# A change to a kernel

A Trainium2 kernel in raw Bass. Each change is traced through the code before it is run; then its result is given, and at the end why.

## The inputs

From the reference program:

~~~python
kernel_name = 'mk_conv_preact_d4_conv_nhwc128_r2_472845'
~~~

The reference program's inputs, by name, type and shape:

~~~text
x: float32 [1, 192, 192, 64]
L0_conv_mask: float32 [1, 192, 192]
L0_conv_ln1_w: float32 [64]
L0_conv_ln1_b: float32 [64]
L0_conv_Wl: float32 [64, 64]
L0_conv_Wr: float32 [64, 64]
L0_conv_Wlg: float32 [64, 64]
L0_conv_Wrg: float32 [64, 64]
L0_conv_Wog: float32 [64, 64]
L0_conv_ln2_w: float32 [64]
L0_conv_ln2_b: float32 [64]
L0_conv_Wout: float32 [64, 64]
L1_conv_mask: float32 [1, 192, 192]
L1_conv_ln_in_w: float32 [64]
L1_conv_ln_in_b: float32 [64]
L1_conv_w_a_p: float32 [64, 64]
L1_conv_b_a_p: float32 [64]
L1_conv_w_a_g: float32 [64, 64]
L1_conv_b_a_g: float32 [64]
L1_conv_w_b_p: float32 [64, 64]
L1_conv_b_b_p: float32 [64]
L1_conv_w_b_g: float32 [64, 64]
L1_conv_b_b_g: float32 [64]
L1_conv_w_g: float32 [64, 64]
L1_conv_b_g: float32 [64]
L1_conv_ln_out_w: float32 [64]
L1_conv_ln_out_b: float32 [64]
L1_conv_w_o: float32 [64, 64]
L1_conv_b_o: float32 [64]
L2_conv_norm_a: float32 [64]
L2_conv_norm_b: float32 [64]
L2_conv_Wl: float32 [64, 64]
L2_conv_bl: float32 [64]
L2_conv_Wr: float32 [64, 64]
L2_conv_br: float32 [64]
L2_conv_Wlg: float32 [64, 64]
L2_conv_blg: float32 [64]
L2_conv_Wrg: float32 [64, 64]
L2_conv_brg: float32 [64]
L2_conv_Wog: float32 [64, 64]
L2_conv_bog: float32 [64]
L2_conv_on_a: float32 [64]
L2_conv_on_b: float32 [64]
L2_conv_Wo: float32 [64, 64]
L2_conv_bo: float32 [64]
L3_conv_mask: bool [1, 192]
L3_conv_W_lr: float32 [64, 256]
L3_conv_W_gate: float32 [64, 64]
L3_conv_ln_w: float32 [64]
L3_conv_ln_b: float32 [64]
L3_conv_W_out: float32 [64, 64]
~~~

## The kernel

This version passes the check below. Parts that the changes do not touch are left out, as marked.

~~~python
from contextlib import ExitStack
import concourse.bass as bass
from concourse import mybir
F32 = mybir.dt.float32
BF16 = mybir.dt.bfloat16
U8 = mybir.dt.uint8
ALU = mybir.AluOpType
ACT = mybir.ActivationFunctionType
P = 128
C = 64
N = 192
HALF = N // 2
ROWS = 2
TILE = ROWS * N
TILES = HALF // ROWS
TAIL = N - P
COLS = 3 * C
RING = 4
TURNS = TILES // RING
PAIRS = RING // 2
PIECES = 6
SUBS = ROWS * TILES
GROUP = 4
GROUPS = C // GROUP
CHUNKS = TILE // P
LAYERS = 4
GN_EPS = 1e-5
LN_EPS = 1e-5
LN_W, LN_B, GATE_B, LN2_W, LN2_B, OUT_B, NCOL = 0, 1, 2, 3, 4, 5, 6
K_CENTRE, K_GROUP, K_IDENT, K_SEL, NCONST = 0, 128, 256, 384, 386
HAS_LN = (True, True, True, False)
IN_PARTS = (False, True, True, True)
HAS_MASK = (True, True, False, True)
GATE_FIRST = (True, False, True, False)
T_SCALE = (1.0, 1.0, 1.0 / N, 1.0)
def build_triangle_layers(nc, x_in, params, consts, mask3_k, mask3_row, x_out):
    scratch = nc.dram_tensor("x_scratch", [TILES, P, TILE], F32).ap()
    gate_dram = nc.dram_tensor("gate_scratch", [TILES, P, TILE], F32).ap()
    t_f32 = nc.dram_tensor("t_scratch", [C, N * N], F32).ap()
    t_bf16 = nc.dram_tensor("t_scratch_bf16", [C, N * N], BF16).ap()
    with ExitStack() as ctx:
        def sb(name, shape, dt=F32):
            return ctx.enter_context(nc.sbuf_tensor(name, shape, dt))
        def sem(name):
            return ctx.enter_context(nc.semaphore(name))
        def sems(name, n=RING):
            return [sem(f"{name}{i}") for i in range(n)]
# ... lines 48 to 56 left out
        act_out = sb("act_out", [P, 2, TILE])
# ... lines 58 to 68 left out
        out_bias = sb("out_bias", [P, 2])
        mask = sb("mask", [P, 2, N])
        mask_k8 = sb("mask_k8", [P, 2], U8)
        mask_k = sb("mask_k", [P, 2])
        mask_row8 = sb("mask_row8", [P, N], U8)
        k = sb("k", [P, NCONST])
        centre_bf = sb("centre_bf", [P, P], BF16)
        w_centre = sb("w_centre", [P, P])
        half_col = sb("half_col", [P, 2 * CHUNKS])
# ... lines 78 to 83 left out
        ps = ctx.enter_context(nc.psum_tensor("ps", [P, 8, 512], F32))
# ... lines 85 to 88 left out
        k_centre = k[:, K_CENTRE:K_CENTRE + P]
        k_group = k[:, K_GROUP:K_GROUP + P]
        k_ident = k[:, K_IDENT:K_IDENT + P]
        k_sel = k[:, K_SEL:K_SEL + 2]
        gn_mean, gn_dev, gn_q, gn_ve, gn_a, gn_b, gn_cb = (gn[:, i:i + 1] for i in range(7))
        x_loaded = sems("x_loaded", PIECES)
        in_loaded, gate_stored = sems("in_loaded"), sems("gate_stored")
        t_loaded, res_loaded, gate_loaded, new_stored = (
            sems(name, PAIRS) for name in ("t_loaded", "res_loaded", "gate_loaded", "new_stored"))
        planes_stored = sems("planes_stored", 2)
        consts_loaded, params_loaded, turned_stored = sem("consts_loaded"), sem("params_loaded"), sem("turned_stored")
        consts_ready, shift_ready, bias_mm, params_chain, params_ready = (
            sem("consts_ready"), sem("shift_ready"), sem("bias_mm"), sem("params_chain"), sem("params_ready"))
        mask_ready = sem("mask_ready")
        stats_done, gn_dve, gn_pe, gn_pool = sem("stats_done"), sem("gn_dve"), sem("gn_pe"), sem("gn_pool")
        a_z, a_cen, a_sq, a_var, a_ve, a_rstd, a_rb, a_bc, a_xn = (
            sem("a_" + s) for s in ("z", "cen", "sq", "var", "ve", "rstd", "rb", "bc", "xn"))
        a_hi, a_lo = sem("a_hi"), sem("a_lo")
        a_gate_mm, a_gate, a_proj, a_sig, a_masked, a_free = (
            sem("a_" + s) for s in ("gate_mm", "gate", "proj", "sig", "masked", "free"))
        b1_mm, b1_main, b1_tail = sem("b1_mm"), sem("b1_main"), sem("b1_tail")
        b2_z, b2_cen, b2_sq, b2_var, b2_std, b2_rstd, b2_rb, b2_bc, b2_zn = (
            sem("b2_" + s) for s in ("z", "cen", "sq", "var", "std", "rstd", "rb", "bc", "zn"))
        b2_aff, b2_val, b2_out, b2_gated, b2_new, b2_stat, b2_turned = (
            sem("b2_" + s) for s in ("aff", "val", "out", "gated", "new", "stat", "turned"))
        def x_src(l):
            return x_in if l == 0 else scratch
        def x_dst(l):
            return x_out if l == LAYERS - 1 else scratch
        def lr_view(l):
            flat = lr[:, :].bitcast(BF16)[:, 0:COLS * N] if l == 0 else lr[:, :]
            return flat.rearrange("p (c r) -> p c r", r=N)
        turned = lr[:, 0:N * HALF].rearrange("p (j i) -> p j i", i=HALF)
        x_all = lr[:, COLS * N // 2:].rearrange("p (t f) -> p t f", f=TILE)
        def t_dram(l):
            return t_bf16 if l == 0 else t_f32
        def t_tiles(l, n):
            return t_dram(l).rearrange("c (h t f) -> h c t f", h=2, f=TILE)[:, :, bass.ds(n, 2), :]
        def two_tiles(dram, n):
            return dram.rearrange("t p f -> p t f")[:, bass.ds(n, 2), :]
        def t_slots(l, s, count=1):
            if l == 0:
                return in_ring[:, s:s + count, :].bitcast(BF16)[:, :, 0:TILE]
            return in_ring[:, s:s + count, :]
        def plane_out(l, g):
            main = in_ring[:, 2 * g:2 * g + 2, :].rearrange("p a b -> p (a b)")
            tail = cen[:, g, :]
            if l == 0:
                main, tail = main.bitcast(BF16)[:, 0:GROUP * N], tail.bitcast(BF16)[:, 0:2 * N]
            return main.rearrange("p (d q) -> p d q", q=N), tail.rearrange("p (d q) -> p d q", q=N)
        def in_count(l):
            return 16 * TURNS * (l - 1)
        n_params = [4 + HAS_LN[l] + (1 if l < 2 else (2 if HAS_MASK[l] else 0)) for l in range(LAYERS)]
        def params_count(l):
            return 16 * sum(n_params[:l + 1])
        def gated_before(l):
            return sum(TILES for m in range(l) if not GATE_FIRST[m])
        def val_before(l):
            return sum(TILES for m in range(l) if GATE_FIRST[m])
        def parts_before(l):
            return sum(TILES for m in range(l) if IN_PARTS[m])
        def masked_before(l):
            return sum(SUBS for m in range(l) if HAS_MASK[m])
        def slot_free(eng, semaphore, value):
            if not (isinstance(value, int) and value <= 0):
                eng.wait_ge(semaphore, value)
        def over_tiles(eng, step, reach=RING):
            last = TURNS - reach // RING
            for s in range(RING):
                step(s, 0, s, TILES - 1 - s)
            with eng.Fori(1, last) as i:
                for s in range(RING):
                    step(i * RING + s, i, s, reach)
            for n in range(last * RING, TILES):
                step(n, n // RING, n % RING, TILES - 1 - n)
        block = ctx.enter_context(nc.Block())
        @block.sync
        def _(sp):
            sp.dma_start(k[:, :], consts).then_inc(consts_loaded, 16)
            def load_params(l):
                pr = params[l]
# ... lines 170 to 174 left out
                sp.dma_start(cols[:, l % 2, :], pr["cols"]).then_inc(params_loaded, 16)
                if "mask" in pr:
                    sp.dma_start(mask[:, :, :], pr["mask"]).then_inc(params_loaded, 16)
                elif HAS_MASK[l]:
                    sp.dma_start(mask_k8[:, :], mask3_k).then_inc(params_loaded, 16)
                    sp.dma_start(mask_row8[:, :], mask3_row).then_inc(params_loaded, 16)
# ... lines 181 to 184 left out
            def phase_a(l):
                src, used = x_src(l), (a_z if HAS_LN[l] else a_xn)
                lead = RING if HAS_LN[l] else 1
                def load(n, s):
                    sp.dma_start(in_ring[:, s, :], src[n, :, :]).then_inc(in_loaded[s], 16)
                def step(n, i, s, ahead):
                    if l and ahead >= RING + lead:
                        sp.wait_ge(used, l * TILES + n + lead + 1)
                        load(n + lead + RING, (s + lead) % RING)
                    sp.wait_ge(a_gate, l * TILES + n + 1)
                    sp.dma_start(gate_dram[n, :, :], gate_ring[:, s, :]).then_inc(gate_stored[s], 16)
                if l:
                    for n in range(RING):
                        load(n, n)
                    for n in range(lead):
                        sp.wait_ge(used, l * TILES + n + 1)
                        load(RING + n, n)
                over_tiles(sp, step, 2 * RING)
            def phase_b1(l):
                dram = t_dram(l).rearrange("(g d) (i j) -> g i d j", d=GROUP, j=N)
                for g in range(GROUPS):
                    main, tail = plane_out(l, g % 2)
                    sp.wait_ge(b1_main, l * GROUPS + g + 1)
                    sp.dma_start(dram[g, 0:P, :, :], main).then_inc(planes_stored[g % 2], 16)
                    sp.wait_ge(b1_tail, l * GROUPS + g + 1)
                    for e in range(2):
                        sp.dma_start(dram[g, P:N, e::2, :], tail[TAIL * e:TAIL * e + TAIL, :, :])\
                            .then_inc(planes_stored[g % 2], 16)
            def phase_b2(l):
                src, dst = x_src(l), x_dst(l)
                for s in range(2):
                    sp.wait_ge(planes_stored[s], (l + 1) * 48 * (GROUPS // 2))
                for s in range(RING):
                    sp.wait_ge(gate_stored[s], (l + 1) * 16 * TURNS)
                def load_t(n, s):
                    for h in range(2):
                        sp.dma_start(t_slots(l, s, 2)[C * h:C * h + C, :, :], t_tiles(l, n)[h, :, :, :])\
                            .then_inc(t_loaded[s // 2], 16)
                def load_gate(n, s):
                    sp.dma_start(gate_ring[:, s:s + 2, :], two_tiles(gate_dram, n)).then_inc(gate_loaded[s // 2], 16)
                def load_res(n, s):
                    sp.dma_start(res_ring[:, s:s + 2, :], two_tiles(src, n)).then_inc(res_loaded[s // 2], 16)
                def gate_used(n):
                    if GATE_FIRST[l]:
                        sp.wait_ge(b2_val, val_before(l) + n + 1)
                    else:
                        sp.wait_ge(b2_gated, gated_before(l) + n + 1)
                for n in range(0, RING, 2):
                    load_t(n, n)
                    load_gate(n, n)
                    load_res(n, n)
                for n in range(0, RING, 2):
                    sp.wait_ge(b2_z, l * TILES + n + 2)
                    load_t(RING + n, n)
                def step(n, i, s, ahead):
                    if s % 2 == 0:
                        return
                    if ahead >= 2 * RING:
                        sp.wait_ge(b2_z, l * TILES + n + RING + 1)
                        load_t(n - 1 + 2 * RING, s - 1)
                    if ahead >= RING:
                        gate_used(n)
                        load_gate(n - 1 + RING, s - 1)
                    sp.wait_ge(b2_new, l * TILES + n + 1)
                    if l != 1:
                        sp.dma_start(two_tiles(dst, n - 1), new_ring[:, s - 1:s + 1, :]).then_inc(new_stored[s // 2], 16)
                    if ahead >= RING:
                        load_res(n - 1 + RING, s - 1)
                over_tiles(sp, step, 2 * RING)
                if l == 1:
                    sp.wait_ge(b2_turned, TILES)
                    for h in range(2):
                        for h2 in range(2):
                            for r in range(ROWS):
                                s_ap = turned[C * h:C * h + C, h2 * HALF + r:(h2 + 1) * HALF:ROWS, :]
                                d_ap = scratch.rearrange("t (h c) (r h2 i) -> h h2 r c t i", h=2, r=ROWS, h2=2)
                                sp.dma_start(d_ap[h2, h, r, :, :, :], s_ap).then_inc(turned_stored, 16)
                    sp.wait_ge(turned_stored, 16 * 8)
                else:
                    stores = sum(1 for m in range(l + 1) if m != 1)
                    for s in range(PAIRS):
                        sp.wait_ge(new_stored[s], stores * 16 * TURNS)
            for l in range(LAYERS):
                phase_a(l)
                sp.wait_ge(a_free, (l + 1) * SUBS + 2)
                if l + 1 < LAYERS:
                    load_params(l + 1)
# ... lines 272 to 274 left out
        def _(pe):
            def params_biases(l):
                pe.wait_ge(params_loaded, params_count(l))
                pe.wait_ge(shift_ready, l + 1)
                if HAS_LN[l]:
                    nc.tensor.matmul(ps[:, 7, 0:512], shift_w[:, :], w_proj, start=True, stop=True)
                nc.tensor.matmul(ps[:, 6, 400:401], w_gate[:, :], shift_col[:, :], start=True, stop=True)
                nc.tensor.matmul(ps[:, 6, 402:403], w_out[:, :], cols[:, l % 2, LN2_B:LN2_B + 1],
                                 start=True, stop=True).then_inc(bias_mm, 1)
            def group_norm(l):
                pe.wait_ge(gn_dve, 7 * l + 1)
                nc.tensor.matmul(ps[:, 6, 0:1], k_group, mv[:, 0:1], start=True, stop=True).then_inc(gn_pe, 1)
                pe.wait_ge(gn_dve, 7 * l + 4)
                nc.tensor.matmul(ps[:, 6, 2:3], k_group, gn_q, start=True, stop=True).then_inc(gn_pe, 1)
                pe.wait_ge(gn_dve, 7 * l + 6)
                nc.tensor.matmul(ps[:, 6, 4:5], k_centre, gn_b, start=True, stop=True).then_inc(gn_pe, 1)
            def phase_a(l):
                base = l * TILES
                ln = HAS_LN[l]
                pe.wait_ge(gn_dve, 7 * (l + 1))
                pe.wait_ge(params_ready, l + 1)
                passes = ((0, 0), (1, 0), (0, 1)) if IN_PARTS[l] else ((0, 0),)
                def moving(part, s):
                    return xn_parts[:, s % 2, part, :] if IN_PARTS[l] else val[:, s % 2, :]
                def gate_weights(part):
                    return w_gate_parts[:, part, :] if IN_PARTS[l] else w_gate[:, :]
                def proj_weights(part, h):
                    return w_parts[:, part, h, :] if IN_PARTS[l] else w_whole[:, h, :]
                def centre(n, i, s):
                    if l:
                        pe.wait_ge(in_loaded[s], in_count(l) + 16 * (i + 1))
                    slot_free(pe, a_sq, base + n - 1)
                    x = in_ring[:, s, :] if l else x_all[:, n, :]
                    nc.tensor.matmul(ps[:, s % 2, 0:TILE], w_centre[:, :], x, start=True, stop=True).then_inc(a_z, 1)
                def variance(n, s):
                    pe.wait_ge(a_sq, base + n + 1)
                    slot_free(pe, a_xn, base + n - 1)
                    for j in range(CHUNKS):
                        mm = nc.tensor.matmul(ps[:, 2, TILE + 2 * j:TILE + 2 * j + 2],
                                              sq[:, s % 2, P * j:P * j + P], k_sel, start=True, stop=True)
                    mm.then_inc(a_var, 1)
                def spread(n, s, newest):
                    pe.wait_ge(a_rb, base + n + 1)
                    pe.wait_ge(a_ve, base + newest + 1)
                    for j in range(CHUNKS):
                        mm = nc.tensor.transpose(ps[:, 2, P * j:P * j + P], rb[:, s % 2, P * j:P * j + P], k_ident)
                    mm.then_inc(a_bc, 1)
                def gate(n, s):
                    if IN_PARTS[l]:
                        pe.wait_ge(a_lo, parts_before(l) + n + 1)
                    else:
                        pe.wait_ge(a_hi, base + n + 1)
                    slot_free(pe, a_gate, base + n)
                    for w, x in passes:
                        mm = nc.tensor.matmul(ps[:, 3, 0:TILE], gate_weights(w), moving(x, s),
                                              start=(w, x) == passes[0], stop=(w, x) == passes[-1])
                    mm.then_inc(a_gate_mm, 1)
                def project(n, s, r):
                    m = ROWS * n + r
                    pe.wait_ge(a_free, l * SUBS + m + 1)
                    banks = [ps[:, 4 + 2 * r + h, 0:2 * COLS].rearrange("p (v c) -> p v c", v=2) for h in range(2)]
                    for w, x in passes:
# ... lines 337 to 341 left out
                    for w, x in passes:
                        start, stop = (w, x) == passes[0], (w, x) == passes[-1]
                        for h in range(2):
                            for e in range(2):
                                mm = nc.tensor.matmul(banks[h][TAIL * e:TAIL * e + TAIL, :, P:COLS],
                                                      moving(x, s)[:, N * r + P:N * r + N],
                                                      proj_weights(w, h)[:, 2 * P + P * e:3 * P + P * e],
                                                      start=start, stop=stop, skip_group_check=True)
                    mm.then_inc(a_proj, 1)
                def step(n, i, s, ahead):
                    gate(n, s)
                    project(n, s, 0)
                    if ln and ahead >= 1:
                        spread(n + 1, (s + 1) % RING, n + min(ahead, 2))
                    if ln and ahead >= 4:
                        centre(n + 4, i + 1, s)
                    project(n, s, 1)
                    if ln and ahead >= 3:
                        variance(n + 3, (s + 3) % RING)
# ... lines 361 to 369 left out
            def phase_b1(l):
                v = lr_view(l)
                pe.wait_ge(a_free, (l + 1) * SUBS + 2)
                def main_lr(d):
                    return v[:, d, :], v[:, C + d, :]
                def tail_lr(d):
                    e = d % 2
                    return (v[TAIL * e:TAIL * e + TAIL, 2 * C + d // 2, :],
                            v[TAIL * e:TAIL * e + TAIL, 2 * C + C // 2 + d // 2, :])
                for g in range(GROUPS):
# ... lines 380 to 382 left out
                    if g >= 2:
                        pe.wait_ge(b1_main, l * GROUPS + g - 1)
                        pe.wait_ge(b1_tail, l * GROUPS + g - 1)
                    for part, first in ((main_lr, True), (tail_lr, False)):
                        for pair in range(2):
                            q = slice(N * pair, N * pair + N)
                            start, stop = first and pair == 0, not first and pair == 1
                            even, odd = GROUP * g + 2 * pair, GROUP * g + 2 * pair + 1
                            for e, d in enumerate((even, odd)):
                                left, right = part(d)
                                nc.tensor.matmul(ps[:, b + e, q], left[:, 0:P], right, start=start, stop=stop,
                                                 skip_group_check=True)
                            for e, d in enumerate((even, odd)):
                                left, right = part(d)
                                mm = nc.tensor.matmul(ps[TAIL * e:TAIL * e + TAIL, b + 2, q], left[:, P:N], right,
                                                      start=start, stop=stop, skip_group_check=True)
                    mm.then_inc(b1_mm, 1)
            def phase_b2(l):
                base = l * TILES
                w_c = centre_bf[:, :] if l == 0 else k_centre
                def centre(n, i, s):
                    pe.wait_ge(t_loaded[s // 2], 32 * (l * TURNS + i + 1))
                    slot_free(pe, b2_sq, base + n - 1)
                    nc.tensor.matmul(ps[:, s % 2, 0:TILE], w_c, t_slots(l, s)[:, 0, :], start=True, stop=True).then_inc(b2_z, 1)
                def variance(n, s):
                    pe.wait_ge(b2_sq, base + n + 1)
                    slot_free(pe, b2_std, base + n - 1)
                    for j in range(CHUNKS):
                        mm = nc.tensor.matmul(ps[:, 6 + s % 2, 2 * j:2 * j + 2],
                                              sq[:, s % 2, P * j:P * j + P], k_sel, start=True, stop=True)
                    mm.then_inc(b2_var, 1)
                def spread(n, s):
                    pe.wait_ge(b2_rb, base + n + 1)
                    slot_free(pe, b2_zn, base + n - 1)
                    for j in range(CHUNKS):
                        mm = nc.tensor.transpose(ps[:, 2 + s % 2, P * j:P * j + P], rb[:, s % 2, P * j:P * j + P],
                                                 k_ident)
                    mm.then_inc(b2_bc, 1)
                def out(n, s):
                    if GATE_FIRST[l]:
                        pe.wait_ge(b2_val, val_before(l) + n + 1)
                    else:
                        pe.wait_ge(b2_zn, base + n + 1)
                    if GATE_FIRST[l]:
                        slot_free(pe, b2_new, base + n - 1)
                    else:
                        slot_free(pe, b2_gated, gated_before(l) + n - 1)
                    nc.tensor.matmul(ps[:, 4 + s % 2, 0:TILE], w_out_s[:, l % 2, :],
                                     (val if GATE_FIRST[l] else xn)[:, s % 2, :], start=True, stop=True)\
                        .then_inc(b2_out, 1)
                lead = 0 if GATE_FIRST[l] else 1
                def step(n, i, s, ahead):
                    if ahead >= 3:
                        variance(n + 3, (s + 3) % RING)
                    if ahead >= 4:
                        centre(n + 4, i + 1, s)
                    if ahead >= 2:
                        spread(n + 2, (s + 2) % RING)
                    if ahead >= lead:
                        out(n + lead, (s + lead) % RING)
                if l + 1 < LAYERS:
                    pe.wait_ge(params_ready, l + 2)
                for n in range(4):
                    centre(n, 0, n)
                for n in range(3):
                    variance(n, n)
                for n in range(2):
                    spread(n, n)
                if lead:
                    out(0, 0)
                over_tiles(pe, step)
            pe.wait_ge(consts_ready, 1)
            params_biases(0)
            group_norm(0)
            for l in range(LAYERS):
                phase_a(l)
                phase_b1(l)
                phase_b2(l)
                if l + 1 < LAYERS:
                    group_norm(l + 1)
        @block.scalar
        def _(act):
            def phase_a(l):
                base = l * TILES
                ln = HAS_LN[l]
                act.wait_ge(gn_dve, 7 * (l + 1))
                act.wait_ge(params_ready, l + 1)
                def centred(n, s):
                    act.wait_ge(a_z, base + n + 1)
                    slot_free(act, a_xn, base + n - RING + 1)
                    slot_free(act, a_var, base + n - 1)
                    nc.scalar.activation(cen[:, s, :], ps[:, s % 2, 0:TILE], ACT.Identity, bias=gn_cb)\
                        .then_inc(a_cen, 1)
                    nc.scalar.activation(sq[:, s % 2, :], ps[:, s % 2, 0:TILE], ACT.Square, bias=gn_cb)\
                        .then_inc(a_sq, 1)
                def spread(n, s):
                    act.wait_ge(a_rstd, base + n + 1)
                    slot_free(act, a_bc, base + n - 1)
                    nc.scalar.activation(rb[:, s % 2, :].rearrange("p (a c) -> p a c", c=C),
                                         rstd[:, s % 2, :].rearrange("p (a o) -> p a o", o=1)
                                         .broadcast_to([P, 2 * CHUNKS, C]), ACT.Copy).then_inc(a_rb, 1)
                def plain(n, i, s):
                    act.wait_ge(in_loaded[s], in_count(l) + 16 * (i + 1))
                    slot_free(act, a_lo, parts_before(l) + n - 1)
                    nc.scalar.activation(xn[:, s % 2, :], in_ring[:, s, :], ACT.Identity, bias=gn_b, scale=gn_a)\
                        .then_inc(a_xn, 1)
                def gate(n, i, s):
                    act.wait_ge(a_gate_mm, base + n + 1)
                    slot_free(act, gate_stored[s], 16 * (l * TURNS + i))
                    nc.scalar.activation(gate_ring[:, s, :], ps[:, 3, 0:TILE], ACT.Sigmoid, bias=gate_bias[:, 0:1])\
                        .then_inc(a_gate, 1)
                def sigmoids(n, s, r):
                    m = ROWS * n + r
                    act.wait_ge(a_proj, l * SUBS + m + 1)
                    act.wait_ge(a_free, l * SUBS + m + 1)
                    nc.scalar.activation(act_out[:, r, :].rearrange("p (h c) -> p h c", h=2),
                                         ps[:, 4 + 2 * r:6 + 2 * r, COLS:2 * COLS], ACT.Sigmoid).then_inc(a_sig, 1)
                def high(n, s):
                    act.wait_ge(a_xn, base + n + 1)
                    slot_free(act, a_proj, l * SUBS + ROWS * (n - 1))
                    out = xn_parts[:, s % 2, 0, :] if IN_PARTS[l] else val[:, s % 2, :]
                    nc.scalar.activation(out, xn[:, s % 2, :], ACT.Copy, bias=1.0 if ln else 0.0).then_inc(a_hi, 1)
                def step(n, i, s, ahead):
                    gate(n, i, s)
                    if not ln and ahead >= 1:
                        plain(n + 1, i + (s + 1) // RING, (s + 1) % RING)
                    if ln and ahead >= 2:
                        spread(n + 2, (s + 2) % RING)
                    sigmoids(n, s, 0)
                    if ahead >= 1:
                        high(n + 1, (s + 1) % RING)
                    if ln and ahead >= 4:
                        centred(n + 4, s)
                    sigmoids(n, s, 1)
                if ln:
                    centred(0, 0)
                    centred(1, 1)
                    spread(0, 0)
                    centred(2, 2)
                    spread(1, 1)
                    centred(3, 3)
                    high(0, 0)
                else:
                    plain(0, 0, 0)
                    high(0, 0)
                over_tiles(act, step)
            def phase_b1(l):
                for g in range(GROUPS):
                    main, _ = plane_out(l, g % 2)
                    act.wait_ge(b1_mm, l * GROUPS + g + 1)
                    if g >= 2:
                        act.wait_ge(planes_stored[g % 2], 48 * (l * (GROUPS // 2) + g // 2))
                    b = 3 * (g % 2)
                    nc.scalar.activation(main.rearrange("p (a e) q -> p e a q", e=2),
                                         ps[:, b:b + 2, 0:2 * N].rearrange("p e (a q) -> p e a q", q=N),
                                         ACT.Copy).then_inc(b1_main, 1)
            def phase_b2(l):
                base = l * TILES
                def centred(n, s):
                    act.wait_ge(b2_z, base + n + 1)
                    slot_free(act, b2_zn, base + n - RING + 1)
                    slot_free(act, b2_var, base + n - 1)
                    nc.scalar.activation(cen[:, s, :], ps[:, s % 2, 0:TILE], ACT.Copy, scale=T_SCALE[l])\
                        .then_inc(b2_cen, 1)
                    nc.scalar.activation(sq[:, s % 2, :], ps[:, s % 2, 0:TILE], ACT.Square, scale=T_SCALE[l])\
                        .then_inc(b2_sq, 1)
                def deviation(n, s):
                    act.wait_ge(b2_var, base + n + 1)
                    slot_free(act, b2_rstd, base + n - 1)
                    nc.scalar.activation(ve[:, s % 2, :], ps[:, 6 + s % 2, 0:2 * CHUNKS], ACT.Sqrt,
                                         bias=eps_col[:, :]).then_inc(b2_std, 1)
                def spread(n, s):
                    act.wait_ge(b2_rstd, base + n + 1)
                    slot_free(act, b2_bc, base + n - 1)
                    nc.scalar.activation(rb[:, s % 2, :].rearrange("p (a c) -> p a c", c=C),
                                         rstd[:, s % 2, :].rearrange("p (a o) -> p a o", o=1)
                                         .broadcast_to([P, 2 * CHUNKS, C]), ACT.Copy).then_inc(b2_rb, 1)
                def affine(n, s):
                    act.wait_ge(b2_zn, base + n + 1)
                    slot_free(act, b2_val, val_before(l) + n - 1)
                    nc.scalar.activation(act_out[:, s % 2, :], xn[:, s % 2, :], ACT.Identity,
                                         bias=cols[:, l % 2, LN2_B:LN2_B + 1],
                                         scale=cols[:, l % 2, LN2_W:LN2_W + 1]).then_inc(b2_aff, 1)
                def turn(n, s):
                    act.wait_ge(b2_new, base + n + 1)
                    nc.scalar.activation(turned[:, :, bass.ds(ROWS * n, ROWS)].rearrange("p j i -> p i j"),
                                         new_ring[:, s, :].rearrange("p (r j) -> p r j", r=ROWS),
                                         ACT.Copy).then_inc(b2_turned, 1)
                def step(n, i, s, ahead):
                    if ahead >= 2:
                        spread(n + 2, (s + 2) % RING)
                    if GATE_FIRST[l] and ahead >= 1:
                        affine(n + 1, (s + 1) % RING)
                    if ahead >= 3:
                        deviation(n + 3, (s + 3) % RING)
                    if l == 1 and not (isinstance(n, int) and n == 0):
                        turn(n - 1, (s - 1) % RING)
                    if ahead >= 4:
                        centred(n + 4, s)
                for n in range(4):
                    centred(n, n)
                    if n:
                        deviation(n - 1, n - 1)
                    if n >= 2:
                        spread(n - 2, n - 2)
                if GATE_FIRST[l]:
                    affine(0, 0)
                over_tiles(act, step)
                if l == 1:
                    turn(TILES - 1, RING - 1)
# ... lines 593 to 597 left out
        def _(dve):
# ... lines 599 to 602 left out
            nc.vector.memset(eps_col[:, :], LN_EPS)
            nc.vector.tensor_copy(centre_bf[:, :], k_centre).then_inc(consts_ready, 1)
            chain = [0]
            def params_scaled(l):
                c = cols[:, l % 2, :]
                def link(ins):
                    chain[0] += 1
                    ins.then_inc(params_chain, 1)
                    dve.wait_ge(params_chain, chain[0])
                dve.wait_ge(params_loaded, params_count(l))
# ... lines 613 to 631 left out
                if IN_PARTS[l]:
                    if not IN_PARTS[l - 1]:
                        for h in range(2):
                            nc.vector.memset(w_parts[C - C * h:2 * C - C * h, :, h, :], 0.0)
# ... lines 636 to 640 left out
                    link(nc.vector.tensor_tensor(w_gate_parts[:, 1, :], w_gate[:, :], w_gate_parts[:, 0, :],
                                                 ALU.subtract))
                if HAS_MASK[l] and l >= 2:
                    nc.vector.tensor_copy(mask_k[:, :], mask_k8[:, :]).then_inc(mask_ready, 1)
                    dve.wait_ge(mask_ready, 1)
                    for t in range(2):
                        nc.vector.tensor_scalar(mask[:, t, :], mask_row8[:, :], mask_k[:, t:t + 1], None, ALU.mult)
                if GATE_FIRST[l]:
                    nc.vector.tensor_copy(out_bias[:, l % 2:l % 2 + 1], c[:, OUT_B:OUT_B + 1])
                    nc.vector.tensor_copy(w_out_s[:, l % 2, :], w_out[:, :]).then_inc(params_ready, 1)
                else:
                    nc.vector.tensor_tensor(out_bias[:, l % 2:l % 2 + 1], ps[:, 6, 402:403], c[:, OUT_B:OUT_B + 1], ALU.add)
                    nc.vector.tensor_scalar(w_out_s[:, l % 2, :], w_out[:, :], c[:, LN2_W:LN2_W + 1], None,
                                            ALU.mult).then_inc(params_ready, 1)
            def group_norm(l):
                b = 7 * l
                dve.wait_ge(stats_done, (l + 1) * TILES)
                nc.vector.bn_aggr(mv[:, :], stats[:, :, :].rearrange("p t s -> p (t s)")).then_inc(gn_dve, 1)
                dve.wait_ge(gn_pe, 3 * l + 1)
                nc.vector.tensor_copy(gn_mean, ps[:, 6, 0:1]).then_inc(gn_dve, 1)
                dve.wait_ge(gn_dve, b + 2)
                nc.vector.tensor_tensor(gn_dev, mv[:, 0:1], gn_mean, ALU.subtract).then_inc(gn_dve, 1)
                dve.wait_ge(gn_dve, b + 3)
                nc.vector.scalar_tensor_tensor(gn_q, gn_dev, gn_dev, mv[:, 1:2], ALU.mult, ALU.add).then_inc(gn_dve, 1)
                dve.wait_ge(gn_pe, 3 * l + 2)
                nc.vector.tensor_scalar(gn_ve, ps[:, 6, 2:3], GN_EPS, None, ALU.add).then_inc(gn_dve, 1)
                dve.wait_ge(gn_pool, l + 1)
                nc.vector.tensor_scalar(gn_b, gn_mean, gn_a, -1.0, ALU.mult, ALU.mult).then_inc(gn_dve, 1)
                nc.vector.tensor_scalar(w_centre[:, :], k_centre, gn_a, None, ALU.mult)
                dve.wait_ge(gn_pe, 3 * l + 3)
                nc.vector.tensor_copy(gn_cb, ps[:, 6, 4:5]).then_inc(gn_dve, 1)
            def phase_a(l):
                base = l * TILES
                ln = HAS_LN[l]
                out4 = lr_view(l).rearrange("p c (h r) -> p h c r", h=2)
                if l:
                    dve.wait_ge(b1_mm, l * GROUPS)
                if l == 2:
                    dve.wait_ge(turned_stored, 16 * 8)
                def var_eps(n, s):
                    dve.wait_ge(a_var, base + n + 1)
                    slot_free(dve, a_rstd, base + n - 1)
                    nc.vector.tensor_scalar(ve[:, s % 2, :], ps[:, 2, TILE:TILE + 2 * CHUNKS], LN_EPS, None,
                                            ALU.add).then_inc(a_ve, 1)
                def normalise(n, s):
                    dve.wait_ge(a_bc, base + n + 1)
                    dve.wait_ge(a_cen, base + n + 1)
                    if IN_PARTS[l]:
                        slot_free(dve, a_lo, parts_before(l) + n - 1)
                    else:
                        slot_free(dve, a_hi, base + n - 1)
                    nc.vector.tensor_tensor(xn[:, s % 2, :], ps[:, 2, 0:TILE], cen[:, s, :], ALU.mult)\
                        .then_inc(a_xn, 1)
                def low(n, s):
                    dve.wait_ge(a_hi, base + n + 1)
                    nc.vector.scalar_tensor_tensor(xn_parts[:, s % 2, 1, :], xn[:, s % 2, :], 1.0 if ln else 0.0,
                                                   xn_parts[:, s % 2, 0, :], ALU.add, ALU.subtract).then_inc(a_lo, 1)
                def glu(n, r):
                    m = ROWS * n + r
                    if HAS_MASK[l]:
                        dve.wait_ge(a_masked, masked_before(l) + m + 1)
                    else:
                        dve.wait_ge(a_sig, l * SUBS + m + 1)
                    nc.vector.tensor_tensor(out4[:, :, :, m], ps[:, 4 + 2 * r:6 + 2 * r, 0:COLS],
                                            act_out[:, r, :].rearrange("p (h c) -> p h c", h=2),
                                            ALU.mult).then_inc(a_free, 1)
                def step(n, i, s, ahead):
                    if ln and ahead >= 2:
                        var_eps(n + 2, (s + 2) % RING)
                    if not (isinstance(n, int) and n == 0):
                        glu(n - 1, 1)
                    if ln and ahead >= 1:
                        normalise(n + 1, (s + 1) % RING)
                    if IN_PARTS[l] and ahead >= 1:
                        low(n + 1, (s + 1) % RING)
                    glu(n, 0)
                if ln:
                    var_eps(0, 0)
                    var_eps(1, 1)
                    normalise(0, 0)
                if IN_PARTS[l]:
                    low(0, 0)
                over_tiles(dve, step)
                glu(TILES - 1, 1)
            def phase_b1(l):
                for g in range(GROUPS):
                    if g == GROUPS // 2 and l + 1 < LAYERS:
                        params_scaled(l + 1)
                    _, tail = plane_out(l, g % 2)
                    dve.wait_ge(b1_mm, l * GROUPS + g + 1)
                    if g >= 2:
                        dve.wait_ge(planes_stored[g % 2], 48 * (l * (GROUPS // 2) + g // 2))
                    nc.vector.tensor_copy(tail, ps[:, 3 * (g % 2) + 2, 0:2 * N].rearrange("p (a q) -> p a q", q=N))\
                        .then_inc(b1_tail, 1)
            def phase_b2(l):
                base = l * TILES
                def inverse(n, s):
                    dve.wait_ge(b2_std, base + n + 1)
                    slot_free(dve, b2_rb, base + n - 1)
                    nc.vector.reciprocal(rstd[:, s % 2, :], ve[:, s % 2, :]).then_inc(b2_rstd, 1)
                def normalise(n, s):
                    dve.wait_ge(b2_bc, base + n + 1)
                    dve.wait_ge(b2_cen, base + n + 1)
                    if GATE_FIRST[l]:
                        slot_free(dve, b2_aff, val_before(l) + n - 1)
                    else:
                        slot_free(dve, b2_out, base + n - 1)
                    nc.vector.tensor_tensor(xn[:, s % 2, :], ps[:, 2 + s % 2, 0:TILE], cen[:, s, :], ALU.mult)\
                        .then_inc(b2_zn, 1)
                def finish(n, i, s):
                    bias = out_bias[:, l % 2:l % 2 + 1]
                    dve.wait_ge(b2_out, base + n + 1)
                    if GATE_FIRST[l]:
                        dve.wait_ge(res_loaded[s // 2], 16 * (l * TURNS + i + 1))
                        slot_free(dve, new_stored[s // 2], 16 * (l // 2 * TURNS + i))
                        nc.vector.scalar_tensor_tensor(new_ring[:, s, :], ps[:, 4 + s % 2, 0:TILE], bias,
                                                       res_ring[:, s, :], ALU.add, ALU.add).then_inc(b2_new, 1)
                    else:
                        dve.wait_ge(gate_loaded[s // 2], 16 * (l * TURNS + i + 1))
                        slot_free(dve, b2_new, base + n - 1)
                        nc.vector.scalar_tensor_tensor(val[:, s % 2, :], ps[:, 4 + s % 2, 0:TILE], bias,
                                                       gate_ring[:, s, :], ALU.add, ALU.mult).then_inc(b2_gated, 1)
                def statistics(n, s):
                    dve.wait_ge(b2_new, base + n + 1)
                    nc.vector.bn_stats(stats[:, n, :], new_ring[:, s, :]).then_inc(stats_done, 1)
                lead = 0 if GATE_FIRST[l] else 1
                def step(n, i, s, ahead):
                    if ahead >= 3:
                        inverse(n + 3, (s + 3) % RING)
                    if ahead >= 2:
                        normalise(n + 2, (s + 2) % RING)
                    if not (isinstance(n, int) and n == 0) and l + 1 < LAYERS:
                        statistics(n - 1, (s - 1) % RING)
                    if ahead >= lead:
                        finish(n + lead, i + (s + lead) // RING, (s + lead) % RING)
                for n in range(3):
                    inverse(n, n)
                    if n:
                        normalise(n - 1, n - 1)
                if lead:
                    finish(0, 0, 0)
                over_tiles(dve, step)
                if l + 1 < LAYERS:
                    statistics(TILES - 1, RING - 1)
# ... lines 785 to 789 left out
            group_norm(0)
            for l in range(LAYERS):
                phase_a(l)
                phase_b1(l)
                phase_b2(l)
                if l + 1 < LAYERS:
                    group_norm(l + 1)
        @block.gpsimd
        def _(pool):
            half_set = sem("half_set")
            nc.gpsimd.memset(half_col[:, :], -0.5).then_inc(half_set, 1)
            pool.wait_ge(half_set, 1)
            def group_norm(l):
                pool.wait_ge(gn_dve, 7 * l + 5)
                nc.gpsimd.tensor_tensor(gn_a, gn_ve, half_col[:, 0:1], ALU.pow).then_inc(gn_pool, 1)
            def phase_a(l):
                base = l * TILES
                ln = HAS_LN[l]
                mask4 = mask[:, :, :].rearrange("p t (h r) -> p t h r", h=2)
                pool.wait_ge(params_ready, l + 1)
                def inverse(n, s):
                    pool.wait_ge(a_ve, base + n + 1)
                    slot_free(pool, a_rb, base + n - 1)
                    nc.gpsimd.tensor_tensor(rstd[:, s % 2, :], ve[:, s % 2, :], half_col[:, :], ALU.pow)\
                        .then_inc(a_rstd, 1)
                def masked(n, r):
                    m = ROWS * n + r
                    pool.wait_ge(a_sig, l * SUBS + m + 1)
                    sig = act_out[:, r, :].rearrange("p (h c) -> p h c", h=2)
                    for t, (lo, hi) in enumerate(((0, P), (P, COLS))):
                        row = mask4[:, t, :, m].rearrange("p (h o) -> p h o", o=1).broadcast_to([P, 2, hi - lo])
                        ins = nc.gpsimd.tensor_tensor(sig[:, :, lo:hi], sig[:, :, lo:hi], row, ALU.mult)
                    ins.then_inc(a_masked, 1)
                def step(n, i, s, ahead):
                    if HAS_MASK[l] and not (isinstance(n, int) and n == 0):
                        masked(n - 1, 1)
                    if ln and ahead >= 2:
                        inverse(n + 2, (s + 2) % RING)
                    if HAS_MASK[l]:
                        masked(n, 0)
                if ln:
                    inverse(0, 0)
                    inverse(1, 1)
                over_tiles(pool, step)
                if HAS_MASK[l]:
                    masked(TILES - 1, 1)
            def phase_b2(l):
                base = l * TILES
                def gated(n, i, s):
                    pool.wait_ge(b2_aff, val_before(l) + n + 1)
                    pool.wait_ge(gate_loaded[s // 2], 16 * (l * TURNS + i + 1))
                    slot_free(pool, b2_out, base + n - 1)
                    nc.gpsimd.tensor_tensor(val[:, s % 2, :], act_out[:, s % 2, :], gate_ring[:, s, :], ALU.mult)\
                        .then_inc(b2_val, 1)
                def residual(n, i, s):
                    pool.wait_ge(b2_gated, gated_before(l) + n + 1)
                    pool.wait_ge(res_loaded[s // 2], 16 * (l * TURNS + i + 1))
                    if l == 1:
                        slot_free(pool, b2_turned, n - RING + 1)
                        slot_free(pool, stats_done, (l + 1) * TILES + n - RING + 1)
                    else:
                        pool.wait_ge(new_stored[s // 2], 16 * (2 * TURNS + i))
                    nc.gpsimd.tensor_tensor(new_ring[:, s, :], val[:, s % 2, :], res_ring[:, s, :], ALU.add)\
                        .then_inc(b2_new, 1)
                def step(n, i, s, ahead):
                    if not GATE_FIRST[l]:
                        residual(n, i, s)
                    elif ahead >= 1:
                        gated(n + 1, i + (s + 1) // RING, (s + 1) % RING)
                if GATE_FIRST[l]:
                    gated(0, 0, 0)
                over_tiles(pool, step)
            group_norm(0)
            for l in range(LAYERS):
# ... lines 864 to 867 left out
def shape_constants():
    import numpy as np
    k = np.zeros((P, NCONST), np.float32)
    part = np.arange(P)
    same_half = part[:, None] // C == part[None, :] // C
    k[:, K_CENTRE:K_CENTRE + P] = np.eye(P) - same_half / C
    k[:, K_GROUP:K_GROUP + P] = (part[:, None] % C // 2 == part[None, :] % C // 2) / 4
    k[:, K_IDENT:K_IDENT + P] = np.eye(P)
    for h in range(2):
        k[C * h:C * h + C, K_SEL + h] = 1 / C
    return k
def kernel(**inputs):
# ... lines 880 to 883 left out
    def to_tiles(x):
        return np.ascontiguousarray(x.reshape(2, TILES, ROWS, N, C).transpose(1, 0, 4, 2, 3)).reshape(TILES, P, TILE)
    def blocks(w):
        out = np.zeros((P, P), np.float32)
        out[:C, :C] = w
        out[C:, C:] = w
        return out
    def params(l, left, right, left_g, right_g, gate, out, bias, ln, ln2, gate_b, out_b):
        values, gates = np.concatenate([left, right], 1), np.concatenate([left_g, right_g], 1)
        tails = [[np.concatenate([a[..., e::2], b[..., e::2]], -1) for a, b in ((left, right), (left_g, right_g))]
                 for e in range(2)]
        proj = np.concatenate([values, gates] + tails[0] + tails[1], 1)
        bl, br, blg, brg = bias
        proj_bias = np.concatenate([bl, br, blg, brg] + [b[e::2] for e in range(2) for b in bias])
        ln_w, ln_b = ln
        columns = np.stack([ln_w, ln_b, gate_b, ln2[0], ln2[1], out_b], 1)
        return {"w_proj": np.concatenate([proj, proj], 0), "proj_bias": np.stack([proj_bias] * P),
                "w_gate": blocks(gate), "w_out": blocks(out),
                "cols": np.concatenate([columns, columns], 0)}
    def mask_tiles(m):
        mt = m.reshape(N, N).T
        return np.stack([mt[:P], np.concatenate([mt[P:], mt[P:]], 0)], 1)
# ... lines 906 to 919 left out
    layers[0]["mask"] = mask_tiles(a["mask"])
    layers[1]["mask"] = mask_tiles(b["mask"])
# ... lines 922 to 926 left out
    def dram_in(name, array):
        arrays[name] = np.ascontiguousarray(array)
        return nc.dram_tensor(name, array.shape, mybir.dt.from_np(array.dtype), kind="ExternalInput").ap()
# ... lines 930 to 934 left out
    out_ap = nc.dram_tensor("out", (TILES, P, TILE), F32, kind="ExternalOutput").ap()
# ... lines 936 to 940 left out
~~~

## The check

Each version is built for the chip and then run in the instruction-level simulator with its race detector on. The run must end, and the outputs must be finite and agree with the reference within bounds. A version can fail by a data race, a semaphore race, a deadlock, NaN or inf, wrong values, a read of memory that it has not written, or a refusal by the build. The simulator fills memory that was never written with NaN and refuses most reads of bytes that still belong to an earlier tile.

## Change 1, to the kernel above

~~~diff
--- before.py
+++ after.py
@@ -104,8 +104,8 @@
         a_z, a_cen, a_sq, a_var, a_ve, a_rstd, a_rb, a_bc, a_xn = (
             sem("a_" + s) for s in ("z", "cen", "sq", "var", "ve", "rstd", "rb", "bc", "xn"))
         a_hi, a_lo = sem("a_hi"), sem("a_lo")
-        a_gate_mm, a_gate, a_proj, a_sig, a_masked, a_free = (
-            sem("a_" + s) for s in ("gate_mm", "gate", "proj", "sig", "masked", "free"))
+        a_gate_mm, a_gate, a_proj, a_sig, a_free = (
+            sem("a_" + s) for s in ("gate_mm", "gate", "proj", "sig", "free"))
         b1_mm, b1_main, b1_tail = sem("b1_mm"), sem("b1_main"), sem("b1_tail")
         b2_z, b2_cen, b2_sq, b2_var, b2_std, b2_rstd, b2_rb, b2_bc, b2_zn = (
             sem("b2_" + s) for s in ("z", "cen", "sq", "var", "std", "rstd", "rb", "bc", "zn"))
@@ -147,8 +147,6 @@
             return sum(TILES for m in range(l) if GATE_FIRST[m])
         def parts_before(l):
             return sum(TILES for m in range(l) if IN_PARTS[m])
-        def masked_before(l):
-            return sum(SUBS for m in range(l) if HAS_MASK[m])
         def slot_free(eng, semaphore, value):
             if not (isinstance(value, int) and value <= 0):
                 eng.wait_ge(semaphore, value)
@@ -430,6 +428,9 @@
                     nc.tensor.matmul(ps[:, 4 + s % 2, 0:TILE], w_out_s[:, l % 2, :],
                                      (val if GATE_FIRST[l] else xn)[:, s % 2, :], start=True, stop=True)\
                         .then_inc(b2_out, 1)
+                def keep_clock(count):
+                    for _ in range(count):
+                        nc.tensor.matmul(ps[:, 4, 0:P], centre_bf[:, :], centre_bf[:, :], start=True, stop=True)
                 lead = 0 if GATE_FIRST[l] else 1
                 def step(n, i, s, ahead):
                     if ahead >= 3:
@@ -442,12 +443,16 @@
                         out(n + lead, (s + lead) % RING)
                 if l + 1 < LAYERS:
                     pe.wait_ge(params_ready, l + 2)
+                keep_clock(48)
                 for n in range(4):
                     centre(n, 0, n)
+                keep_clock(6)
                 for n in range(3):
                     variance(n, n)
+                    keep_clock(6)
                 for n in range(2):
                     spread(n, n)
+                    keep_clock(6)
                 if lead:
                     out(0, 0)
                 over_tiles(pe, step)
@@ -506,14 +511,14 @@
                     gate(n, i, s)
                     if not ln and ahead >= 1:
                         plain(n + 1, i + (s + 1) // RING, (s + 1) % RING)
-                    if ln and ahead >= 2:
-                        spread(n + 2, (s + 2) % RING)
                     sigmoids(n, s, 0)
                     if ahead >= 1:
                         high(n + 1, (s + 1) % RING)
                     if ln and ahead >= 4:
                         centred(n + 4, s)
                     sigmoids(n, s, 1)
+                    if ln and ahead >= 2:
+                        spread(n + 2, (s + 2) % RING)
                 if ln:
                     centred(0, 0)
                     centred(1, 1)
@@ -673,6 +678,7 @@
                 base = l * TILES
                 ln = HAS_LN[l]
                 out4 = lr_view(l).rearrange("p c (h r) -> p h c r", h=2)
+                mask4 = mask[:, :, :].rearrange("p t (h r) -> p t h r", h=2)
                 if l:
                     dve.wait_ge(b1_mm, l * GROUPS)
                 if l == 2:
@@ -697,13 +703,18 @@
                                                    xn_parts[:, s % 2, 0, :], ALU.add, ALU.subtract).then_inc(a_lo, 1)
                 def glu(n, r):
                     m = ROWS * n + r
+                    dve.wait_ge(a_sig, l * SUBS + m + 1)
+                    sig = act_out[:, r, :].rearrange("p (h c) -> p h c", h=2)
                     if HAS_MASK[l]:
-                        dve.wait_ge(a_masked, masked_before(l) + m + 1)
+                        for h in range(2):
+                            for t, (lo, hi) in enumerate(((0, P), (P, COLS))):
+                                ins = nc.vector.scalar_tensor_tensor(
+                                    out4[:, h, lo:hi, m], ps[:, 4 + 2 * r + h, lo:hi], mask4[:, t, h, bass.ds(m, 1)],
+                                    sig[:, h, lo:hi], ALU.mult, ALU.mult)
+                        ins.then_inc(a_free, 1)
                     else:
-                        dve.wait_ge(a_sig, l * SUBS + m + 1)
-                    nc.vector.tensor_tensor(out4[:, :, :, m], ps[:, 4 + 2 * r:6 + 2 * r, 0:COLS],
-                                            act_out[:, r, :].rearrange("p (h c) -> p h c", h=2),
-                                            ALU.mult).then_inc(a_free, 1)
+                        nc.vector.tensor_tensor(out4[:, :, :, m], ps[:, 4 + 2 * r:6 + 2 * r, 0:COLS], sig,
+                                                ALU.mult).then_inc(a_free, 1)
                 def step(n, i, s, ahead):
                     if ln and ahead >= 2:
                         var_eps(n + 2, (s + 2) % RING)
@@ -805,34 +816,18 @@
             def phase_a(l):
                 base = l * TILES
                 ln = HAS_LN[l]
-                mask4 = mask[:, :, :].rearrange("p t (h r) -> p t h r", h=2)
-                pool.wait_ge(params_ready, l + 1)
                 def inverse(n, s):
                     pool.wait_ge(a_ve, base + n + 1)
                     slot_free(pool, a_rb, base + n - 1)
                     nc.gpsimd.tensor_tensor(rstd[:, s % 2, :], ve[:, s % 2, :], half_col[:, :], ALU.pow)\
                         .then_inc(a_rstd, 1)
-                def masked(n, r):
-                    m = ROWS * n + r
-                    pool.wait_ge(a_sig, l * SUBS + m + 1)
-                    sig = act_out[:, r, :].rearrange("p (h c) -> p h c", h=2)
-                    for t, (lo, hi) in enumerate(((0, P), (P, COLS))):
-                        row = mask4[:, t, :, m].rearrange("p (h o) -> p h o", o=1).broadcast_to([P, 2, hi - lo])
-                        ins = nc.gpsimd.tensor_tensor(sig[:, :, lo:hi], sig[:, :, lo:hi], row, ALU.mult)
-                    ins.then_inc(a_masked, 1)
                 def step(n, i, s, ahead):
-                    if HAS_MASK[l] and not (isinstance(n, int) and n == 0):
-                        masked(n - 1, 1)
-                    if ln and ahead >= 2:
+                    if ahead >= 2:
                         inverse(n + 2, (s + 2) % RING)
-                    if HAS_MASK[l]:
-                        masked(n, 0)
                 if ln:
                     inverse(0, 0)
                     inverse(1, 1)
-                over_tiles(pool, step)
-                if HAS_MASK[l]:
-                    masked(TILES - 1, 1)
+                    over_tiles(pool, step)
             def phase_b2(l):
                 base = l * TILES
                 def gated(n, i, s):
~~~

### Trace

1. The diff, in order.
 - Semaphore `a_masked` and helper `masked_before` go.
 - PE, `phase_b2`: new `keep_clock(count)` writes `ps[:, 4, 0:P]` (bank 4, bytes 0 to 511 of each partition) from `centre_bf`, with no wait and no increment. It is called with 48 before the first `centre`, 6 after the four centres, and 6 after each of three variances and two spreads.
 - ACT, `phase_a`: `spread(n + 2)` moves behind `sigmoids(n, s, 1)`. touches `rb`, `rstd`, `a_rstd`, `a_bc`, `a_rb`.
 - DVE, `phase_a`: `mask4` is added. `glu` waits on `a_sig`, and for masked layers issues four `scalar_tensor_tensor` with a `[P, 1]` scalar, the last one incrementing `a_free`.
 - Pool, `phase_a`: `masked` and the `params_ready` wait go, and `over_tiles` runs only for LN layers.

2. The removed names. `a_masked` was incremented by Pool `masked` and waited on by DVE `glu`; both uses go. `masked_before` was used only in that `glu`. No printed line still refers to either.

3. Operands of the new `glu`. For h=0, t=0, r=0: in0 is `ps[:, 4, 0:128]`, in1 is `sig[:, 0, 0:128]` in SBUF, the scalar is `mask4[:, 0, 0, bass.ds(m, 1)]`, which is `[P, 1]` fp32, and the output is `out4[:, 0, 0:128, m]`. For t=1 the width is 64. The four pieces cover 2 × 192 columns, as the single instruction did. The Trainium skill's PSUM page allows a VectorE instruction one tensor input from PSUM, and here there is exactly one. For h=1, r=1 the bank is 4+2+1 = 7, inside `6:8`. The product is value × mask × sigmoid, the same factors as before.

4. Who writes the mask before DVE reads it? For layers 0 and 1 a DMA counted in `params_loaded` writes it, and `params_scaled` on DVE waits for `params_count(l)`. For layer 3 DVE writes it itself in `params_scaled(3)`, during `phase_b1(2)`, with the whole of `phase_b2(2)` and its waits in between. The next overwrite by DMA comes after `sp.wait_ge(a_free, (l + 1) * SUBS + 2)`. The `+ 2` fits the slot arithmetic of `sigmoids`, whose wait for m=0 is 1 and for m=2 is 3, so two initial increments are implied in left-out lines. The final `a_free` then covers the last masked read. Closed.

5. Can ACT overwrite `act_out[:, r]` while DVE reads it? `sigmoids` for m=2 waits for `a_free` ≥ 3, that is, sub-tile 0 finished. For m=95 it needs 96, which is 2 + 94, so sub-tiles 0 to 93 are finished and slot r=1 last held 93. The increment sits on the fourth instruction, and the three before it are on the same strict FIFO engine. The sigmoid's result is covered by `a_sig`.

6. Does the moved ACT `spread` make a cycle? Trip n=1: PE `spread(2)` needs `a_rb` 3, produced by ACT at the end of step 0, after `sigmoids(0, 0, 1)`. That needs `a_proj` 2, from PE `project(0, 0, 1)` in PE step 0, which precedes PE step 1. ACT `high(2)` in step 1 needs `normalise(2)`, which needs `a_bc` 3 from PE `spread(2)`, already supplied. ACT `centred(5)` needs `a_z` 6, from PE `centre(5)` right after that spread, and `a_var` 4 from `variance(3)` in PE step 0. ACT `spread(3)` then needs `a_rstd` 4: Pool `inverse(3)` in step 1 needs `a_ve` 4 and `a_rb` 2, both earlier. Near the end, n=45 is the last trip with `ahead >= 2` (48 tiles) and spreads 47; PE needs that in step 46. No cycle.

7. Pool without its `params_ready` wait: `inverse` uses `ve`, `rstd` and `half_col`. `a_ve` orders `ve`, and `half_set` orders `half_col`. For layer 3, Pool goes straight to `residual`, which waits for `b2_gated`, `res_loaded` and `new_stored`. Parameters are not read. This closes.

8. Who else holds bank 4 when `keep_clock(48)` starts? In `phase_b1` ACT reads `ps[:, b:b + 2, 0:2 * N]` with `b = 3 * (g % 2)`. The last group is g=15 (GROUPS = 64/4 = 16), so b=3 and ACT reads banks 3 and 4, columns 0 to 383. DVE reads bank 5. The PE matmuls for g=15 write `ps[:, b + e, q]`, with e=1 giving bank 4.

9. Does any wait place the filler behind that read? PE's printed waits for g=15 are `b1_main` ≥ 16l + 14 and `b1_tail` ≥ 16l + 14, covering groups 0 to 13 only. After the last `mm.then_inc(b1_mm, 1)`, PE enters `phase_b2`. Its sole wait is `pe.wait_ge(params_ready, l + 2)`. DVE raises that inside `params_scaled(l + 1)`, called at g = 8 before the tail copy of group 8. PE could not have reached group 15 without later DVE copies, so the wait is already met. For l=3 there is no wait at all. Lines 380 to 382 are left out, but they precede the g=15 matmuls and so cannot wait for a read that follows them.

10. Does the ordering of the passing code cover the new write? Its first PSUM write in `phase_b2` is `centre(0)`, which waits for `t_loaded` ≥ 32·(l·TURNS + 1). SP issues those loads only after `planes_stored` reaches (l+1)·48·8, and the group 15 main store waits for `b1_main` 16l + 16. That chain proves ACT's read is over, but it reaches PE inside `centre`, after the 48 fillers. The fillers stand in front of it.

11. The overlap in layer 0. The last group-15 matmul raises `b1_mm` to 16, one of the two counts (with `planes_stored[1]`) that ACT waits for before it reads banks 3 and 4. PE directly issues 48 matmuls with `start=True` onto bank 4, columns 0 to 127, all 128 partitions. The bytes ACT must copy as columns 0 to 127 of plane 61 (even, odd = 60, 61 for pair 0) are overwritten. The Trainium skill's PSUM page says a TensorE write and a ScalarE read in one bank and quadrant raise a collision. Only the order of PE and ACT streams could separate them, and these are independent engines.

12. The later fillers. They follow `centre(0)` on PE and precede `out(0)`, which also writes bank 4, so no DVE `finish` reads it yet. By then the chain of step 10 has been met. `centre_bf` is bf16 on both sides, 128 by 128, written before `consts_ready`. These are harmless.

13. Weighing: the mask move, ACT reordering and Pool cuts all close. The 48 fillers conflict with ACT's unordered read of bank 4 on every schedule, first at the end of layer 0's `phase_b1`. Corrupted plane values would follow, but the unordered access is met first. The expected report is a data race on PSUM bank 4 between the PE write and the ACT read.

Verdict before the run: it fails with a data race (chance of passing: 3 in 100).

### Result

The version failed with a data race.

~~~text
PsumBankConflict: PSUM bank conflict (core 0): Activation READ(ps) and the earlier PE WRITE(ps) both use PSUM bank 4, partitions 0-31, and nothing orders them: the earlier instruction is PE instruction #1245 and engine Activation is only synchronized with PE instructions through #1225.
Prior Instruction I-2107 :  PE Matmult out=[dt.float32@ps_set+2048:[[4096, 128], [1, 128]]] in=[dt.bfloat16@centre_bf_set:[[128, 128], [1, 128]], dt.bfloat16@centre_bf_set:[[128, 128], [1, 128]]] start_tensor_calc=True stop_tensor_calc=True tile_size=(128, 128) tile_position=(0, 0) 
Current Instruction I-6581 : ACT Activation wait:S[planes_stored1]>=336 out=[dt.bfloat16@in_ring_set+1536:[[3072, 128], [192, 2], [384, 2], [1, 192]]] in=[dt.float32@ps_set+1536:[[4096, 128], [512, 2], [1, 384]], 0, 1, 0] func=ActivationFunctionType.Copy  update:S[b1_main]++1
~~~

## Trying a fix

Steps 8 to 11 found this fault: `planes_stored1` >= 336 is 48 * 7, layer 0's group 15. `ps_set+2048` is bank 4, written by `keep_clock(48)`; the Activation read at `ps_set+1536` spans banks 3 and 4. PE needs that read's `b1_main` increment first.

~~~diff
--- before.py
+++ after.py
@@ -444,4 +444,5 @@
                 if l + 1 < LAYERS:
                     pe.wait_ge(params_ready, l + 2)
+                pe.wait_ge(b1_main, (l + 1) * GROUPS)
                 keep_clock(48)
                 for n in range(4):
~~~

`b1_main` reaches (l + 1) * GROUPS only when ACT has finished group 15, so every filler follows the last read of bank 4. DVE reads bank 5 there, and `out` comes after the fillers. ACT's last copy needs `b1_mm` and earlier stores, none of which waits for the fillers, so no cycle forms. The next layer's increments follow later PE work. What remains is a second fault hidden in the mask move or the reordered `spread`; both trace clean. Chance of passing: 90 in 100.

The patched version passed the check.

The run confirms that the added wait removes the reported conflict and that the rest of the change, left as it was, passes with it; the patched version was not run on a chip. The patch cures the fault without surplus order: the fillers share a bank with ACT's last copy. It gives up the overlap of the first 48 fillers with that copy and with what ACT does and waits for before it. The later `keep_clock(6)` calls stand behind the same wait.

## Why change 1 failed

The rule, from the message and the Trainium skill's PSUM page: two engines that use one bank and quadrant must be ordered, whatever each does there. Before the change, PE's first write of `phase_b2` was `centre(0)`, held by `t_loaded`, which SP's loads raise only after the last plane stores. A chip can be harmed too: by that page an overlap raises `PSUM_COLLISION`, and by the code fillers that run ahead of the copy overwrite columns of a plane still to be copied.

The trace in hindsight. The forecast before the run was right. Step 9 decided it, with steps 8 and 10: the printed waits cover groups 0 to 13, `params_ready` is already met, and the `t_loaded` chain sits behind the 48 fillers. Step 4 infers the two initial `a_free` increments from left-out lines, and says so. The patched version keeps the rest of the change and passes, which bears out in the simulator what steps 4 to 7 and 12 concluded on the mask reads, the moved `spread`, the Pool cuts and the later fillers. The corrupted values of step 13 were not observed, since the race was reported first.

To carry over. When filler matmuls or other PSUM writes are put at the start of a phase, check that every other engine's last access to their bank and quadrant, read or write, is ordered before them. The data wait that guarded the old first write does not cover writes placed ahead of it.
